# A change to a kernel

A Trainium2 kernel in raw Bass. Each change is traced through the code before it is run; then its result is given, and at the end why.

## The inputs

The reference program's inputs, by name, type and shape:

~~~text
L0_attn_x: float32 [2, 2048, 256]
L0_attn_ln1_w: float32 [256]
L0_attn_ln1_b: float32 [256]
L0_attn_ln2_w: float32 [256]
L0_attn_ln2_b: float32 [256]
L0_attn_in_proj_w: float32 [1024, 256]
L0_attn_conv_w: float32 [512, 1, 4]
L0_attn_conv_b: float32 [512]
L0_attn_x_proj_w: float32 [160, 512]
L0_attn_dt_proj_w: float32 [512, 128]
L0_attn_dt_proj_b: float32 [512]
L0_attn_A_log: float32 [512, 16]
L0_attn_D_skip: float32 [512]
L0_attn_out_proj_w: float32 [256, 512]
L0_attn_ff_proj_w: float32 [1024, 256]
L0_attn_ff_out_w: float32 [256, 512]
L0_ffn_router_w: float32 [256, 8]
L0_ffn_Wa: float32 [8, 256, 128]
L0_ffn_Wb: float32 [8, 128, 256]
~~~

## The kernel

This version passes the check below. Parts that the changes do not touch are left out, as marked.

~~~python
import math
from contextlib import ExitStack
import concourse.bass as bass
from concourse import mybir
B, L, DM, DI, S, TAPS, DTR, HID = 2, 2048, 256, 512, 16, 4, 128, 1024
NE, RANK = 8, 128
P = 128
T = 256
SUB = T // P
KM = DM // P
NJ = DI // P
NC = L // T
G = 4
NG = S // G
RINGG = 2
RB = 2
RC = 4
RA = 4
AHEAD = 2
CONV_SLOTS = {6: (1, 2), 7: (3,)}
SP_SLOT = 12
ADDED = (1, 4, 7, 9)
POOL_PRODUCTS = (7, 8, 10, 12)
F1 = HID // 2 // P
EPS = 1e-5
NORM_FLOOR = 1e-12
LIFT = 20
C_CONVW, C_CONVB, C_DTB, C_DSKIP, C_ALOG = 0, NJ * TAPS, NJ * TAPS + NJ, NJ * TAPS + 2 * NJ, NJ * TAPS + 3 * NJ
C_LN1W = C_ALOG + NJ * S
C_LN1B, C_LN2W, C_LN2B = C_LN1W + KM, C_LN1W + 2 * KM, C_LN1W + 3 * KM
NPAR = C_LN1W + 4 * KM
FRONT_UNITS = ["uT", "x0", "x1", "low", "bc", "dt0", "dt1", "z0", "z1"]
BACK_UNITS = ["op", "vT", "G0", "G1", "A0", "A1", "fo", "xeT", "rt", "wa0", "wa1", "cT", "wa2", "wa3"]
RING = 3
WB_BANK = 2
LINKS_FRONT = 2
LINKS_BACK = 2 + 2 + 9
def count(per_step, step, k):
    c, b = step
    value = c * (2 * per_step) + (per_step * b + k)
    return max(value, 0) if isinstance(value, int) else value
TAIL = 5
def is_first(step):
    return isinstance(step[0], int) and step == (0, 0)
def is_last(step):
    return isinstance(step[0], int) and step == (NC - 1, B - 1)
def prev(step):
    c, b = step
    return (c, 0) if b else (c - 1, 1)
def products(engine, k):
    on_pool = sum(s < k for s in POOL_PRODUCTS)
    return on_pool if engine == "pool" else k - on_pool
def sums(k):
    return k - sum(s < k for s in ADDED)
def drive(eng, front, main, back, tail):
    def step(before, now, after):
        for s in range(S):
            if now:
                main(s, now)
            if before and not is_first(before):
                tail(s, prev(before))
            if before:
                back(s, before)
            if after:
                front(s, after)
    step(None, None, (0, 0))
    step(None, (0, 0), (0, 1))
    step((0, 0), (0, 1), (1, 0))
    with eng.Fori(1, NC - 1) as c:
        step((c - 1, 1), (c, 0), (c, 1))
        step((c, 0), (c, 1), (c + 1, 0))
    step((NC - 2, 1), (NC - 1, 0), (NC - 1, 1))
    step((NC - 1, 0), (NC - 1, 1), None)
    step((NC - 1, 1), None, None)
    for s in range(TAIL):
        tail(s, (NC - 1, 1))
def mamba_moe(nc, x, params, w_in, w_x, w_dt, w_out, w_ff, w_fo, w_a, w_b, w_r, bc_scratch, cw_scratch, out):
    f32 = mybir.dt.float32
    ALU = mybir.AluOpType
    ACT = mybir.ActivationFunctionType
    X = mybir.AxisListType.X
    x_v = x.rearrange("b (c j p) d -> c b p j d", p=P, j=SUB)
    out_v = out.rearrange("b (c j p) d -> c b p j d", p=P, j=SUB)
    ctx = ExitStack()
    with ctx:
        def sb(name, shape):
            return ctx.enter_context(nc.sbuf_tensor(name, shape, f32))
        def sem(name):
            return ctx.enter_context(nc.semaphore(name))
        par = sb("par", [P, NPAR])
        w_in_sb = sb("w_in_sb", [P, KM, 2 * DI])
        w_x_sb = sb("w_x_sb", [P, NJ, DTR + 2 * S])
        w_dt_sb = sb("w_dt_sb", [P, DI])
        w_out_sb = sb("w_out_sb", [P, NJ, DM])
        w_ff_sb = sb("w_ff_sb", [P, KM, HID])
        w_fo_sb = sb("w_fo_sb", [P, F1, DM])
        w_a_sb = sb("w_a_sb", [P, KM, NE * RANK])
        w_b_sb = sb("w_b_sb", [P, NE, DM])
        w_r_sb = sb("w_r_sb", [P, KM, NE])
        ident = sb("ident", [P, P])
        earlier = sb("earlier", [P, NE, NE])
        neg_a = sb("neg_a", [P, NJ, S])
        exp_a = sb("exp_a", [P, NJ, S])
        eps_c = sb("eps_c", [P, 1])
        lift_c = sb("lift_c", [P, 1])
        xf = sb("xf", [P, SUB, DM])
        xn = sb("xn", [P, B, SUB, DM])
        un = sb("un", [P, SUB, DM])
        uT = sb("uT", [P, KM, T])
        xm = sb("xm", [P, B, NJ, TAPS - 1 + T])
        acc = sb("acc", [P, NJ, T])
        xc = sb("xc", [P, B, NJ, T])
        sz = sb("sz", [P, B, NJ, T])
        low = sb("low", [P, T])
        bc = sb("bc", [2 * S, T])
        sp_e = sb("sp_e", [P, NJ, T])
        sp_l = sb("sp_l", [P, NJ, T])
        dt = sb("dt", [P, B, NJ, T])
        u = sb("u", [P, B, NJ, T])
        bn = [sb(f"bn{k}", [P, SUB, 6]) for k in range(4)]
        mv = [sb(f"mv{k}", [P, SUB, 2]) for k in range(4)]
        lnv = [sb(f"lnv{k}", [P, SUB]) for k in range(4)]
        rstd = [sb(f"rstd{k}", [P, SUB]) for k in range(4)]
        pause = sb("pause", [P, 1])
        bB = sb("bB", [P, RINGG, G, T])
        bC = sb("bC", [P, RINGG, G, T])
        dA = sb("dA", [P, RA, NJ, T])
        bx = sb("bx", [P, RB, NJ, T])
        h = sb("h", [P, RB, NJ, T])
        hC = sb("hC", [P, RC, NJ, T])
        state = sb("state", [P, B, NJ, S])
        xb = sb("xb", [P, SUB, DM])
        yg = sb("yg", [P, NJ, T])
        x1 = sb("x1", [P, SUB, DM])
        nx = sb("nx", [P, SUB, DM])
        nT = sb("nT", [P, KM, T])
        hg = sb("hg", [P, F1, T])
        x2 = sb("x2", [P, SUB, DM])
        nrm = sb("nrm", [P, 3, SUB])
        lnn = sb("lnn", [P, SUB])
        rn = sb("rn", [P, SUB])
        lg = sb("lg", [P, SUB, NE])
        lgm = sb("lgm", [P, SUB, NE])
        mx = sb("mx", [P, SUB])
        pr = sb("pr", [P, SUB, NE])
        gt = sb("gt", [P, SUB, NE, NE])
        eq = sb("eq", [P, SUB, NE, NE])
        rank = sb("rank", [P, SUB, NE])
        psel = sb("psel", [P, SUB, NE])
        den = sb("den", [P, SUB])
        rden = sb("rden", [P, SUB])
        cw = sb("cw", [P, SUB, NE])
        cT = sb("cT", [NE, T])
        cbc = sb("cbc", [P, NE, T])
        psy = [ctx.enter_context(nc.psum_tensor(f"psy{i}", [P, 2, T], f32)) for i in range(2)]
        psf = [ctx.enter_context(nc.psum_tensor(f"psf{i}", [P, 2, T], f32)) for i in range(RING)]
        psb = [ctx.enter_context(nc.psum_tensor(f"psb{i}", [P, 2, T], f32)) for i in range(RING)]
        loaded = {k: sem(f"loaded_{k}") for k in ("par", "in", "x", "dt", "out", "ff", "fo", "a", "b", "r")}
        ident_zero, ident_ready = sem("ident_zero"), sem("ident_ready")
        earlier_one, earlier_ready = sem("earlier_one"), sem("earlier_ready")
        consts_ready, state_zero, halo_zero = sem("consts_ready"), sem("state_zero"), sem("halo_zero")
        a_exp, a_ready = sem("a_exp"), sem("a_ready")
        filled_f, filled_b = sem("filled_f"), sem("filled_b")
        wb_filled = sem("wb_filled")
        xf_loaded, xb_loaded = sem("xf_loaded"), sem("xb_loaded")
        stats = [sem(f"stats{k}") for k in range(4)]
        lnv_done = [sem(f"lnv_done{k}") for k in range(4)]
        rstd_done = [sem(f"rstd_done{k}") for k in range(4)]
        xn_done, un_done, uT_done = sem("xn_done"), sem("un_done"), sem("uT_done")
        halo_moved, xm_done = sem("halo_moved"), sem("xm_done")
        tap0_done, conv_tap = sem("tap0_done"), sem("conv_tap")
        z_copied, sz_done, xc_done = sem("z_copied"), sem("sz_done"), sem("xc_done")
        low_done, bc_done = sem("low_done"), sem("bc_done")
        bc_stored = sem("bc_stored")
        b_loaded = [sem(f"b_loaded{i}") for i in range(RINGG)]
        c_loaded = [sem(f"c_loaded{i}") for i in range(RINGG)]
        relu_done, sp_exp, sp_ln = sem("relu_done"), sem("sp_exp"), sem("sp_ln")
        sp_one, sp_masked = sem("sp_one"), sem("sp_masked")
        sp_back, sp_rest, sp_added = sem("sp_back"), sem("sp_rest"), sem("sp_added")
        dt_done, u_done = sem("dt_done"), sem("u_done")
        exp_done, scan_done = sem("exp_done"), sem("scan_done")
        bx_done = {"dve": sem("bx_dve_done"), "pool": sem("bx_pool_done")}
        hc_done, state_saved = sem("hc_done"), sem("state_saved")
        pair_added, y_summed = sem("pair_added"), sem("y_summed")
        y_skip, yg_done = sem("y_skip"), sem("yg_done")
        xn_copied = sem("xn_copied")
        x1_done, x1x_done = sem("x1_done"), sem("x1x_done")
        vn_done, vT_done = sem("vn_done"), sem("vT_done")
        gate_done, hg_done = sem("gate_done"), sem("hg_done")
        x2_done, xe_done, xeT_done = sem("x2_done"), sem("xe_done"), sem("xeT_done")
        nrm_done, lnn_done, rn_done = sem("nrm_done"), sem("lnn_done"), sem("rn_done")
        lgm_done, pr_done, cw_done, cT_done = sem("lgm_done"), sem("pr_done"), sem("cw_done"), sem("cT_done")
        cw_stored, cbc_loaded = sem("cw_stored"), sem("cbc_loaded")
        hE_done, fin_done, out_stored = sem("hE_done"), sem("fin_done"), sem("out_stored")
        front_chain, back_chain = sem("front_chain"), sem("back_chain")
        def pcol(col):
            return par[:, col:col + 1]
        def front_bank(name):
            return psf[FRONT_UNITS.index(name) % RING]
        def back_bank(name):
            return psb[BACK_UNITS.index(name) % RING]
        def front_use(name, m):
            return count(len(FRONT_UNITS), m, FRONT_UNITS.index(name) + 1)
        def back_use(name, m):
            return count(len(BACK_UNITS), m, BACK_UNITS.index(name) + 1)
        def front_use_before(name, m):
            return count(len(FRONT_UNITS), m, FRONT_UNITS.index(name) + 1 - len(FRONT_UNITS))
        def back_use_before(name, m):
            return count(len(BACK_UNITS), m, BACK_UNITS.index(name) + 1 - len(BACK_UNITS))
        def products_done(engine, m, k):
            turns, k = divmod(k, S)
            return count(products(engine, S), m, turns * products(engine, S) + products(engine, k))
        def sums_done(m, k):
            turns, k = divmod(k, S)
            return count(sums(S), m, turns * sums(S) + sums(k))
        block = ctx.enter_context(nc.Block())
        @block.sync
        def _(sp):
            def flat(w):
                return w[:, :, :].rearrange("p k m -> p (k m)") if len(w.shape) == 3 else w[:, :]
            sp.dma_start(par[:, :], params).then_inc(loaded["par"], 16)
            for key, dst, src in (("in", w_in_sb, w_in), ("x", w_x_sb, w_x), ("dt", w_dt_sb, w_dt)):
                sp.dma_start(flat(dst), src).then_inc(loaded[key], 16)
            late = [("out", w_out_sb, w_out), ("ff", w_ff_sb, w_ff), ("fo", w_fo_sb, w_fo), ("r", w_r_sb, w_r),
                    ("a", w_a_sb, w_a), ("b", w_b_sb, w_b)]
            def store_out(m):
                sp.wait_ge(fin_done, count(1, m, 1))
                sp.dma_start(out_v[m[0], m[1]], x2[:, :, :]).then_inc(out_stored, 16)
            def value(v):
                if not isinstance(v, int):
                    sp.compute_val(v)
                return v
            def readers(m, g):
                k = G * (g - RINGG + 1)
                return (value(products_done("dve", m, k)), value(products_done("pool", m, k)), value(count(S, m, k)))
            def load_group(m, g, read):
                by_dve, by_pool, by_hc = read
                sp.wait_ge(bx_done["dve"], by_dve)
                sp.wait_ge(bx_done["pool"], by_pool)
                sp.dma_start(bB[:, g % RINGG], bc_scratch[g * G:(g + 1) * G, :].partition_broadcast(P)
                             ).then_inc(b_loaded[g % RINGG], 16)
                sp.wait_ge(hc_done, by_hc)
                sp.dma_start(bC[:, g % RINGG], bc_scratch[S + g * G:S + (g + 1) * G, :].partition_broadcast(P)
                             ).then_inc(c_loaded[g % RINGG], 16)
            def front(s, m):
                if s == 10:
                    spread, read = value(count(16 * NG // RINGG, m, 0)), value(count(1, m, 1))
                    for i in range(RINGG):
                        sp.wait_ge(b_loaded[i], spread)
                        sp.wait_ge(c_loaded[i], spread)
                    sp.wait_ge(bc_done, read)
                    sp.dma_start(bc_scratch, bc[:, :]).then_inc(bc_stored, 16)
                if s == 11:
                    stored, read = value(count(16, m, 16)), readers(m, 0)
                    sp.wait_ge(bc_stored, stored)
                    load_group(m, 0, read)
                if s == 15 and is_first(m):
                    for key, dst, src in late:
                        sp.dma_start(flat(dst), src).then_inc(loaded[key], 16)
            def main(s, n):
                if s in (0, 4, 8):
                    load_group(n, 1 + s // 4, readers(n, 1 + s // 4))
            def tail(s, m):
                if s == 4:
                    store_out(m)
            def back(s, m):
                if s == 13:
                    before, ready = value(count(16, m, 0)), value(count(1, m, 1))
                    stored, used = value(count(16, m, 16)), value(count(1, m, 0))
                    sp.wait_ge(cbc_loaded, before)
                    sp.wait_ge(cT_done, ready)
                    sp.dma_start(cw_scratch, cT[:, :]).then_inc(cw_stored, 16)
                    sp.wait_ge(cw_stored, stored)
                    sp.wait_ge(wb_filled, used)
                    sp.dma_start(cbc[:, :, :], cw_scratch.partition_broadcast(P)).then_inc(cbc_loaded, 16)
            drive(sp, front, main, back, tail)
            sp.wait_ge(out_stored, 16 * B * NC)
        @block.gpsimd
        def _(pool):
            nc.gpsimd.memset(ident[:, :], 0.0).then_inc(ident_zero, 1)
            pool.wait_ge(ident_zero, 1)
            nc.gpsimd.affine_select(out=ident[:, :], in_=ident[:, :], compare_op=ALU.not_equal, fill=1.0,
                                    base=0, pattern=[[-1, P]], channel_multiplier=1).then_inc(ident_ready, 1)
            nc.gpsimd.memset(earlier[:, :, :], 1.0).then_inc(earlier_one, 1)
            pool.wait_ge(earlier_one, 1)
            nc.gpsimd.affine_select(out=earlier[:, :, :], in_=earlier[:, :, :], compare_op=ALU.is_gt, fill=0.0,
                                    base=0, pattern=[[1, NE], [-1, NE]], channel_multiplier=0
                                    ).then_inc(earlier_ready, 1)
            nc.gpsimd.memset(state[:, :, :, :], 0.0).then_inc(state_zero, 1)
            nc.gpsimd.memset(xm[:, :, :, :], 0.0).then_inc(halo_zero, 1)
            pool.wait_ge(state_zero, 1)
            pool.wait_ge(halo_zero, 1)
            def front(s, m):
                b = m[1]
                if s == SP_SLOT:
                    pool.wait_ge(sp_back, count(1, m, 1))
                    nc.gpsimd.tensor_tensor(sp_e[:, :, :], sp_e[:, :, :], acc[:, :, :], ALU.subtract
                                            ).then_inc(sp_rest, 1)
                    pool.wait_ge(sp_rest, count(1, m, 1))
                    nc.gpsimd.tensor_tensor(dt[:, b], dt[:, b], sp_e[:, :, :], ALU.add).then_inc(sp_added, 1)
                if s == 13:
                    pool.wait_ge(dt_done, count(1, m, 1))
                    nc.gpsimd.tensor_tensor(u[:, b], dt[:, b], xc[:, b], ALU.mult).then_inc(u_done, 1)
            def product(s, n):
                r, g = s % RB, s // G
                if s == POOL_PRODUCTS[0]:
                    pool.wait_ge(u_done, count(1, n, 1))
                pool.wait_ge(b_loaded[g % RINGG], count(16 * NG // RINGG, n, 16 * (g // RINGG + 1)))
                pool.wait_ge(scan_done, count(S, n, s + 1 - RB))
                nc.gpsimd.tensor_tensor(bx[:, r], u[:, n[1]],
                                        bB[:, g % RINGG, s % G:s % G + 1, :].to_broadcast([P, NJ, T]),
                                        ALU.mult).then_inc(bx_done["pool"], 1)
            def main(s, n):
                b, r, g = n[1], s % RB, s // G
                if s + 1 in POOL_PRODUCTS:
                    product(s + 1, n)
                pool.wait_ge(scan_done, count(S, n, s + 1))
                if s % G == 0:
                    pool.wait_ge(c_loaded[g % RINGG], count(16 * NG // RINGG, n, 16 * (g // RINGG + 1)))
                pool.wait_ge(y_summed, sums_done(n, s + 1 - RC))
                nc.gpsimd.tensor_tensor(hC[:, s % RC], h[:, r],
                                        bC[:, g % RINGG, s % G:s % G + 1, :].to_broadcast([P, NJ, T]),
                                        ALU.mult).then_inc(hc_done, 1)
                if s - 1 in ADDED:
                    pool.wait_ge(hc_done, count(S, n, s + 1))
                    nc.gpsimd.tensor_tensor(hC[:, s % RC], hC[:, s % RC], hC[:, (s - 1) % RC], ALU.add
                                            ).then_inc(pair_added, 1)
                nc.gpsimd.tensor_copy(state[:, b, :, s:s + 1], h[:, r, :, T - 1:T]).then_inc(state_saved, 1)
            def back(s, m):
                if s == 0:
                    pool.wait_ge(y_skip, count(1, m, 1))
                    pool.wait_ge(sz_done, count(1, m, 1))
                    nc.gpsimd.tensor_tensor(yg[:, :, :], yg[:, :, :], sz[:, m[1]], ALU.mult).then_inc(yg_done, 1)
                if s == 3:
                    pool.wait_ge(xb_loaded, count(16, m, 16))
                    pool.wait_ge(x1_done, count(1, m, 1))
                    nc.gpsimd.tensor_tensor(xb[:, :, :], x1[:, :, :], xb[:, :, :], ALU.add).then_inc(x1x_done, 1)
            drive(pool, front, main, back, lambda s, m: None)
        @block.scalar
        def _(act):
            def load_xf(m):
                act.wait_ge(xn_done, count(1, m, 0))
                act.dma_start(xf[:, :, :], x_v[m[0], m[1]]).then_inc(xf_loaded, 16)
            load_xf((0, 0))
            act.wait_ge(loaded["par"], 16)
            act.wait_ge(consts_ready, 2)
            nc.scalar.preload_act_table_set("natural_log_exp_and_others")
            nc.scalar.activation(exp_a[:, :, :], par[:, C_ALOG:C_ALOG + NJ * S].rearrange("p (j s) -> p j s", s=S),
                                 ACT.Exp).then_inc(a_exp, 1)
            def inv_std(k, m):
                act.wait_ge(stats[k], count(1, m, 1))
                nc.scalar.activation(lnv[k][:, :], mv[k][:, :, 1], ACT.Ln, bias=eps_c[:, :]).then_inc(lnv_done[k], 1)
                act.wait_ge(lnv_done[k], count(1, m, 1))
                nc.scalar.activation(rstd[k][:, :], lnv[k][:, :], ACT.Exp, scale=-0.5).then_inc(rstd_done[k], 1)
            def use_log_exp():
                nc.scalar.preload_act_table_set("natural_log_exp_and_others")
            def front(s, m):
                b = m[1]
                if s == 0 and not is_first(m):
                    load_xf(m)
                if s == 1:
                    inv_std(0, m)
                if s == 2:
                    inv_std(1, m)
                if s == 3:
                    if is_first(m):
                        act.wait_ge(halo_zero, 1)
                    act.wait_ge(conv_tap, count(NJ * (TAPS - 1), m, -NJ * (TAPS - 1)))
                    nc.scalar.activation(xm[:, b, :, 0:TAPS - 1], xm[:, b, :, T:T + TAPS - 1], ACT.Copy
                                         ).then_inc(halo_moved, 1)
                    ps = front_bank("uT")
                    act.wait_ge(filled_f, front_use("uT", m))
                    nc.scalar.activation(uT[:, 0, :], ps[:, 0, :], ACT.Identity, scale=pcol(C_LN1W), bias=pcol(C_LN1B))
                    nc.scalar.activation(uT[:, 1, :], ps[:, 1, :], ACT.Identity, scale=pcol(C_LN1W + 1),
                                         bias=pcol(C_LN1B + 1)).then_inc(uT_done, 1)
                if s == 4:
                    act.wait_ge(halo_moved, count(1, m, 1))
                    act.wait_ge(sp_rest, count(1, m, 0))
                    act.wait_ge(sp_masked, count(1, m, 0))
                    for i in range(2):
                        ps = front_bank(f"x{i}")
                        act.wait_ge(filled_f, front_use(f"x{i}", m))
                        for k in range(2):
                            j = 2 * i + k
                            nc.scalar.activation(acc[:, j, :], ps[:, k, :], ACT.Identity,
                                                 scale=pcol(C_CONVW + j * TAPS + TAPS - 1), bias=pcol(C_CONVB + j)
                                                 ).then_inc(tap0_done, 1)
                        nc.scalar.activation(xm[:, b, 2 * i:2 * i + 2, TAPS - 1:], ps[:, :, :], ACT.Copy
                                             ).then_inc(xm_done, 1)
                if s == 7:
                    act.wait_ge(y_skip, count(1, m, -1))
                    act.wait_ge(conv_tap, count(NJ * (TAPS - 1), m, NJ * (TAPS - 1)))
                    nc.scalar.activation(xc[:, b, :, :], acc[:, :, :], ACT.Silu).then_inc(xc_done, 1)
                if s == 8 and is_first(m):
                    use_log_exp()
                if s == 9:
                    ps = front_bank("low")
                    act.wait_ge(filled_f, front_use("low", m))
                    nc.scalar.activation(low[:, :], ps[:, 0, :], ACT.Copy).then_inc(low_done, 1)
                    ps = front_bank("bc")
                    act.wait_ge(filled_f, front_use("bc", m))
                    act.wait_ge(bc_stored, count(16, m, 0))
                    nc.scalar.activation(bc[:, :], ps[0:2 * S, 0, :], ACT.Copy).then_inc(bc_done, 1)
                if s == 10:
                    act.wait_ge(scan_done, count(S, m, -S))
                    act.wait_ge(sp_added, count(1, m, 0))
                    for i in range(2):
                        ps = front_bank(f"dt{i}")
                        act.wait_ge(filled_f, front_use(f"dt{i}", m))
                        for k in range(2):
                            j = 2 * i + k
                            nc.scalar.activation(sp_e[:, j, :], ps[:, k, :], ACT.Abs, bias=pcol(C_DTB + j))
                            last = nc.scalar.activation(dt[:, b, j, :], ps[:, k, :], ACT.Relu, bias=pcol(C_DTB + j))
                        last.then_inc(relu_done, 1)
                if s == 11:
                    act.wait_ge(relu_done, count(2, m, 2))
                    nc.scalar.activation(sp_e[:, :, :], sp_e[:, :, :], ACT.Exp, scale=-1.0).then_inc(sp_exp, 1)
                if s == 15:
                    act.wait_ge(dt_done, count(1, m, 1))
                    if is_first(m):
                        act.wait_ge(a_ready, 1)
                    decay(0, m)
                if s in (14, 15):
                    i = s - 14
                    ps = front_bank(f"z{i}")
                    act.wait_ge(filled_f, front_use(f"z{i}", m))
                    act.wait_ge(yg_done, count(1, m, -1))
                    nc.scalar.activation(sz[:, b, 2 * i:2 * i + 2, :], ps[:, :, :], ACT.Copy).then_inc(z_copied, 1)
                if s == SP_SLOT:
                    nc.scalar.preload_act_table_set("natural_log")
                    act.wait_ge(sp_one, count(1, m, 1))
                    nc.scalar.activation(sp_l[:, :, :], sp_l[:, :, :], ACT.Ln).then_inc(sp_ln, 1)
                    use_log_exp()
            def decay(s, n):
                act.wait_ge(scan_done, count(S, n, s + 1 - RA))
                for j in range(NJ):
                    last = nc.scalar.activation(dA[:, s % RA, j, :], dt[:, n[1], j, :], ACT.Exp,
                                                scale=neg_a[:, j, s:s + 1])
                last.then_inc(exp_done, 1)
            def main(s, n):
                if s == 8:
                    use_log_exp()
                for k in range(1, AHEAD + 1) if s == 0 else (s + AHEAD,):
                    if k < S:
                        decay(k, n)
                if s == 7:
                    act.wait_ge(z_copied, count(2, n, 2))
                    nc.scalar.activation(sz[:, n[1]], sz[:, n[1]], ACT.Silu).then_inc(sz_done, 1)
            def back(s, m):
                if s == 0:
                    act.wait_ge(x2_done, count(1, m, 0))
                    act.dma_start(xb[:, :, :], x_v[m[0], m[1]]).then_inc(xb_loaded, 16)
                    act.wait_ge(x1x_done, count(1, m, 0))
                    nc.scalar.activation(x1[:, :, :], xn[:, m[1]], ACT.Copy).then_inc(xn_copied, 1)
                if s == 3:
                    inv_std(2, m)
                if s == 4:
                    ps = back_bank("vT")
                    act.wait_ge(filled_b, back_use("vT", m))
                    nc.scalar.activation(nT[:, 0, :], ps[:, 0, :], ACT.Identity, scale=pcol(C_LN2W), bias=pcol(C_LN2B))
                    nc.scalar.activation(nT[:, 1, :], ps[:, 1, :], ACT.Identity, scale=pcol(C_LN2W + 1),
                                         bias=pcol(C_LN2B + 1)).then_inc(vT_done, 1)
                if s == 7:
                    act.wait_ge(filled_b, back_use_before("fo", m))
                    for i in range(2):
                        ps = back_bank(f"G{i}")
                        act.wait_ge(filled_b, back_use(f"G{i}", m))
                        nc.scalar.activation(hg[:, 2 * i:2 * i + 2, :], ps[:, :, :], ACT.Silu).then_inc(gate_done, 1)
                if s == 8 and is_last(m):
                    use_log_exp()
                if s == 9:
                    inv_std(3, m)
                if s == 10:
                    act.wait_ge(nrm_done, count(1, m, 1))
                    nc.scalar.activation(lnn[:, :], nrm[:, 2, :], ACT.Ln, scale=float(2 ** LIFT)).then_inc(lnn_done, 1)
                    act.wait_ge(lnn_done, count(1, m, 1))
                    nc.scalar.activation(rn[:, :], lnn[:, :], ACT.Exp, scale=-0.5, bias=lift_c[:, :]).then_inc(rn_done, 1)
                    ps = back_bank("xeT")
                    act.wait_ge(filled_b, back_use("xeT", m))
                    nc.scalar.activation(nT[:, :, :], ps[:, :, :], ACT.Copy).then_inc(xeT_done, 1)
                if s == 11:
                    act.wait_ge(lgm_done, count(1, m, 1))
                    nc.scalar.activation(pr[:, :, :], lgm[:, :, :], ACT.Exp).then_inc(pr_done, 1)
                if s == 13:
                    ps = back_bank("cT")
                    act.wait_ge(filled_b, back_use("cT", m))
                    act.wait_ge(cw_stored, count(16, m, 0))
                    nc.scalar.activation(cT[:, :], ps[0:NE].rearrange("p k t -> p (k t)")[:, 0:T], ACT.Copy
                                         ).then_inc(cT_done, 1)
            drive(act, front, main, back, lambda s, m: None)
        @block.vector
        def _(dve):
            nc.vector.memset(eps_c[:, :], EPS).then_inc(consts_ready, 1)
            nc.vector.memset(lift_c[:, :], 0.5 * LIFT * math.log(2.0)).then_inc(consts_ready, 1)
            dve.wait_ge(loaded["par"], 16)
            dve.wait_ge(a_exp, 1)
            nc.vector.tensor_scalar(neg_a[:, :, :], exp_a[:, :, :], -1.0, None, ALU.mult).then_inc(a_ready, 1)
            dve.wait_ge(state_zero, 1)
            links = {"f": 0, "b": 0}
            def link(which, m, ins):
                chain, per = (front_chain, LINKS_FRONT) if which == "f" else (back_chain, LINKS_BACK)
                links[which] = links[which] % per + 1
                ins.then_inc(chain, 1)
                dve.wait_ge(chain, count(per, m, links[which]))
            def norm_stats(k, src, which, m):
                for j in range(SUB):
                    last = nc.vector.bn_stats(bn[k][:, j, :], src[:, j, :])
                link(which, m, last)
                nc.vector.memset(pause[:, :], 0.0)
                for j in range(SUB):
                    last = nc.vector.bn_aggr(mv[k][:, j, :], bn[k][:, j, :])
                last.then_inc(stats[k], 1)
            def normalise(k, dst, src, done, m):
                dve.wait_ge(rstd_done[k], count(1, m, 1))
                for j in range(SUB):
                    last = nc.vector.tensor_scalar(dst[:, j, :], src[:, j, :], mv[k][:, j, 0:1], rstd[k][:, j:j + 1],
                                                   ALU.subtract, ALU.mult)
                last.then_inc(done, 1)
            def front(s, m):
                b = m[1]
                if s == 1:
                    dve.wait_ge(xf_loaded, count(16, m, 16))
                    norm_stats(0, xf, "f", m)
                if s == 2:
                    dve.wait_ge(xn_copied, count(1, m, -1))
                    normalise(0, xn[:, b], xf, xn_done, m)
                    dve.wait_ge(xn_done, count(1, m, 1))
                    norm_stats(1, xn[:, b], "f", m)
                if s == 3:
                    dve.wait_ge(filled_f, front_use_before("uT", m))
                    normalise(1, un, xn[:, b], un_done, m)
                if s in CONV_SLOTS:
                    if s == min(CONV_SLOTS):
                        dve.wait_ge(xm_done, count(2, m, 2))
                        dve.wait_ge(tap0_done, count(NJ, m, NJ))
                    for tap in CONV_SLOTS[s]:
                        k = TAPS - 1 - tap
                        for j in range(NJ):
                            if tap > 1:
                                dve.wait_ge(conv_tap, count(NJ * (TAPS - 1), m, (tap - 2) * NJ + j + 1))
                            nc.vector.scalar_tensor_tensor(out=acc[:, j, :], in0=xm[:, b, j, k:k + T],
                                                           scalar=pcol(C_CONVW + j * TAPS + k), in1=acc[:, j, :],
                                                           op0=ALU.mult, op1=ALU.add).then_inc(conv_tap, 1)
                if s == SP_SLOT:
                    dve.wait_ge(sp_exp, count(1, m, 1))
                    nc.vector.tensor_scalar(sp_l[:, :, :], sp_e[:, :, :], 1.0, None, ALU.add).then_inc(sp_one, 1)
                    dve.wait_ge(xc_done, count(1, m, 1))
                    nc.vector.tensor_scalar(acc[:, :, :], sp_e[:, :, :], 1.0, -1.0, ALU.add, ALU.add
                                            ).then_inc(sp_back, 1)
                if s == 13:
                    dve.wait_ge(sp_ln, count(1, m, 1))
                    dve.wait_ge(sp_back, count(1, m, 1))
                    nc.vector.scalar_tensor_tensor(out=sp_l[:, :, :], in0=acc[:, :, :], scalar=0.0, in1=sp_l[:, :, :],
                                                   op0=ALU.is_gt, op1=ALU.mult).then_inc(sp_masked, 1)
                    dve.wait_ge(sp_masked, count(1, m, 1))
                    dve.wait_ge(sp_added, count(1, m, 1))
                    nc.vector.tensor_tensor(dt[:, b], dt[:, b], sp_l[:, :, :], ALU.add).then_inc(dt_done, 1)
                if s == 15:
                    dve.wait_ge(u_done, count(1, m, 1))
                    product(0, m)
            def product(s, n):
                b, r, g = n[1], s % RB, s // G
                dve.wait_ge(b_loaded[g % RINGG], count(16 * NG // RINGG, n, 16 * (g // RINGG + 1)))
                dve.wait_ge(scan_done, count(S, n, s + 1 - RB))
                nc.vector.tensor_tensor(bx[:, r], u[:, b],
                                        bB[:, g % RINGG, s % G:s % G + 1, :].to_broadcast([P, NJ, T]),
                                        ALU.mult).then_inc(bx_done["dve"], 1)
            def main(s, n):
                b, r = n[1], s % RB
                if s + 1 < S and s + 1 not in POOL_PRODUCTS:
                    product(s + 1, n)
                maker = "pool" if s in POOL_PRODUCTS else "dve"
                dve.wait_ge(bx_done[maker], products_done(maker, n, s + 1))
                dve.wait_ge(exp_done, count(S, n, s + 1))
                dve.wait_ge(hc_done, count(S, n, s + 1 - RB))
                dve.wait_ge(state_saved, count(S, n, s + 1 - RB))
                for j in range(NJ):
                    last = nc.vector.tensor_tensor_scan(h[:, r, j, :], dA[:, s % RA, j, :], bx[:, r, j, :],
                                                        state[:, b, j, s:s + 1], ALU.mult, ALU.add)
                last.then_inc(scan_done, 1)
            def weigh(i, m):
                ps = back_bank(f"wa{i}")
                dve.wait_ge(filled_b, back_use(f"wa{i}", m))
                if i == 0:
                    dve.wait_ge(cbc_loaded, count(16, m, 16))
                nc.vector.tensor_tensor(cbc[:, 2 * i:2 * i + 2, :], cbc[:, 2 * i:2 * i + 2, :], ps[:, :, :],
                                        ALU.mult).then_inc(hE_done, 1)
            def tail(s, m):
                if s in (0, 1, 2):
                    weigh(1 + s, m)
                if s == 4:
                    dve.wait_ge(wb_filled, count(1, m, 1))
                    nc.vector.tensor_tensor(x2[:, :, :], x2[:, :, :], psb[WB_BANK][:, :, :], ALU.add
                                            ).then_inc(fin_done, 1)
            def back(s, m):
                b = m[1]
                if s == 0:
                    dve.wait_ge(y_summed, sums_done(m, S))
                    dve.wait_ge(filled_b, back_use_before("op", m))
                    for j in range(NJ):
                        last = nc.vector.scalar_tensor_tensor(out=yg[:, j, :], in0=xc[:, b, j, :],
                                                              scalar=pcol(C_DSKIP + j), in1=psy[j // 2][:, j % 2, :],
                                                              op0=ALU.mult, op1=ALU.add)
                    last.then_inc(y_skip, 1)
                if s == 3:
                    ps = back_bank("op")
                    dve.wait_ge(filled_b, back_use("op", m))
                    dve.wait_ge(xn_copied, count(1, m, 1))
                    nc.vector.tensor_tensor(x1[:, :, :], x1[:, :, :], ps[:, :, :], ALU.add).then_inc(x1_done, 1)
                    dve.wait_ge(x1_done, count(1, m, 1))
                    norm_stats(2, x1, "b", m)
# ... lines 612 to 621 left out
                if s == 9:
# ... lines 623 to 625 left out
                    dve.wait_ge(out_stored, count(16, m, 0))
                    nc.vector.tensor_tensor(x2[:, :, :], xb[:, :, :], ps[:, :, :], ALU.add).then_inc(x2_done, 1)
                    dve.wait_ge(x2_done, count(1, m, 1))
                    norm_stats(3, x2, "b", m)
                if s == 10:
# ... lines 631 to 634 left out
                    link("b", m, nc.vector.tensor_tensor(nrm[:, 1, :], nrm[:, 0, :], rstd[3][:, :], ALU.mult))
                    nc.vector.tensor_scalar(nrm[:, 2, :], nrm[:, 1, :], NORM_FLOOR * NORM_FLOOR, None, ALU.max
                                            ).then_inc(nrm_done, 1)
                if s == 11:
# ... lines 639 to 641 left out
                    for j in range(SUB):
                        last = nc.vector.tensor_scalar(lg[:, j, :], ps[:, 0, j * NE:(j + 1) * NE], rn[:, j:j + 1], None,
                                                       ALU.mult)
                    link("b", m, last)
# ... lines 646 to 648 left out
                if s == 12:
# ... lines 650 to 656 left out
                    link("b", m, nc.vector.tensor_tensor(eq[:, :, :, :], eq[:, :, :, :],
                                                         earlier[:, :, :].unsqueeze(1).to_broadcast([P, SUB, NE, NE]),
                                                         ALU.mult))
                    link("b", m, nc.vector.tensor_tensor(gt[:, :, :, :], gt[:, :, :, :], eq[:, :, :, :], ALU.add))
                    link("b", m, nc.vector.reduce_sum(rank[:, :, :], gt[:, :, :, :], X))
                    link("b", m, nc.vector.scalar_tensor_tensor(out=psel[:, :, :], in0=rank[:, :, :], scalar=1.5,
# ... lines 663 to 672 left out
        def _(pe):
            mm = nc.tensor.matmul
            pe.wait_ge(ident_ready, 1)
            def transposes(dst, src):
                for k in range(KM):
                    for j in range(SUB):
                        last = nc.tensor.transpose(dst[:, k, j * P:(j + 1) * P], src[:, j, k * P:(k + 1) * P], ident[:, :])
                return last
            def project(dst, w, rhs, kt, cols):
                for i, c in enumerate(cols):
                    for k in range(kt):
                        last = mm(dst[:, i, :], w[:, k, c:c + P], rhs[:, k, :], start=k == 0, stop=k == kt - 1)
                return last
            def project_tokens(dst, lhs, w, kt, halves=range(SUB)):
                for j in halves:
                    for k in range(kt):
                        last = mm(dst[:, j, :], lhs[:, k, j * P:(j + 1) * P], w[:, k, :], start=k == 0, stop=k == kt - 1)
                return last
            def first(m, key):
                if is_first(m):
                    pe.wait_ge(loaded[key], 16)
            def front(s, m):
# ... lines 695 to 700 left out
                if s == 4:
                    first(m, "in")
                    pe.wait_ge(z_copied, count(2, m, 0))
                    pe.wait_ge(uT_done, count(1, m, 1))
                    for i in range(2):
# ... lines 706 to 747 left out
            def main(s, n):
                if s > 0:
                    sum_states(s - 1, n)
                if s == S - 1:
                    sum_states(s, n)
            def back(s, m):
                if s == 1:
                    first(m, "out")
                    pe.wait_ge(hE_done, count(NE // 2, m, -1))
                    pe.wait_ge(yg_done, count(1, m, 1))
                    project_tokens(back_bank("op"), yg, w_out_sb, NJ).then_inc(filled_b, 1)
                if s == 4:
                    pe.wait_ge(hE_done, count(NE // 2, m, 0))
                    pe.wait_ge(vn_done, count(1, m, 1))
                    transposes(back_bank("vT"), nx).then_inc(filled_b, 1)
                if s == 5:
                    first(m, "ff")
                    pe.wait_ge(fin_done, count(1, m, 0))
                    pe.wait_ge(vT_done, count(1, m, 1))
                    project(back_bank("G0"), w_ff_sb, nT, KM, [HID // 2, HID // 2 + P]).then_inc(filled_b, 1)
                if s == 6:
                    pe.wait_ge(x1_done, count(1, m, 1))
                    project(back_bank("G1"), w_ff_sb, nT, KM, [HID // 2 + 2 * P, HID // 2 + 3 * P]).then_inc(filled_b, 1)
                if s == 7:
                    project(back_bank("A0"), w_ff_sb, nT, KM, [0, P]).then_inc(filled_b, 1)
                    pe.wait_ge(gate_done, count(2, m, 1))
                    project(back_bank("A1"), w_ff_sb, nT, KM, [2 * P, 3 * P]).then_inc(filled_b, 1)
                if s == 8:
                    first(m, "fo")
                    pe.wait_ge(gate_done, count(2, m, 2))
                    pe.wait_ge(hg_done, count(2, m, 2))
                    project_tokens(back_bank("fo"), hg, w_fo_sb, F1).then_inc(filled_b, 1)
                if s == 10:
                    pe.wait_ge(xe_done, count(1, m, 1))
                    transposes(back_bank("xeT"), nx).then_inc(filled_b, 1)
                    first(m, "r")
                    pe.wait_ge(xeT_done, count(1, m, 1))
                    ps = back_bank("rt")
                    for j in range(SUB):
                        for k in range(KM):
                            last = mm(ps[:, 0, j * NE:(j + 1) * NE], nT[:, k, j * P:(j + 1) * P], w_r_sb[:, k, :],
                                      start=k == 0, stop=k == KM - 1)
                    last.then_inc(filled_b, 1)
                if s == 11:
                    first(m, "a")
                    pe.wait_ge(x2_done, count(1, m, 1))
                    low_rank(0, m)
                if s == 12:
                    low_rank(1, m)
                if s == 13:
                    pe.wait_ge(cw_done, count(1, m, 1))
                    ps = back_bank("cT")
                    for j in range(SUB):
                        last = nc.tensor.transpose(ps[0:NE, 0, j * P:(j + 1) * P], cw[:, j, :], ident[:, :])
                    last.then_inc(filled_b, 1)
            def low_rank(i, m):
                project(back_bank(f"wa{i}"), w_a_sb, nT, KM, [2 * i * RANK, (2 * i + 1) * RANK]).then_inc(filled_b, 1)
# ... lines 805 to 818 left out
def kernel(**inputs):
# ... lines 820 to 822 left out
    def get(name):
        return np.asarray(inputs[name])
    def tiles(w):
        k, m = w.shape
        return np.ascontiguousarray(w.reshape(k // P, P, m).transpose(1, 0, 2).reshape(P, -1))
    def columns(v):
        return tiles(v.reshape(v.shape[0], -1))
# ... lines 830 to 849 left out
    aps = {k: nc.dram_tensor(f"in_{k}", a.shape, f32, kind="ExternalInput").ap() for k, a in arrays.items()}
    bc_scratch = nc.dram_tensor("bc_scratch", (2 * S, T), f32, kind="Internal").ap()
    cw_scratch = nc.dram_tensor("cw_scratch", (NE, T), f32, kind="Internal").ap()
    out = nc.dram_tensor("out_0", (B, L, DM), f32, kind="ExternalOutput").ap()
# ... lines 854 to 858 left out
~~~

## The check

Each version is built for the chip and then run in the instruction-level simulator with its race detector on. The run must end, and the outputs must be finite and agree with the reference within bounds. A version can fail by a data race, a semaphore race, a deadlock, NaN or inf, wrong values, a read of memory that it has not written, or a refusal by the build. The simulator fills memory that was never written with NaN and refuses most reads of bytes that still belong to an earlier tile. The race detector takes semaphore waits and drains, with what follows from them, as order. Queue order serves between TensorE's matmuls and transposes, except in the row-tile case below; on another engine it does not order a compute instruction's write after an earlier compute instruction's read, whatever the distance. It also counts as data races, when nothing orders them, two engines on one PSUM bank and 32-partition quadrant, reads included; two matmuls from different row tiles of one tiling mode into one bank and quadrant; and two Pool instructions in which different Q7 cores both read or both write the same 16 partitions, the cores being counted from each operand's start partition. A wait on an engine's compute instruction covers its earlier compute instructions. Most reads of SBUF or PSUM bytes last written under another tensor's name are refused, padding included.

## Change 1, to the kernel above

~~~diff
--- before.py
+++ after.py
@@ -18,9 +18,10 @@
 RA = 4
 AHEAD = 2
 CONV_SLOTS = {6: (1, 2), 7: (3,)}
-SP_SLOT = 12
+MASK_SLOT = 12
+SP_SLOT = 11
 ADDED = (1, 4, 7, 9)
-POOL_PRODUCTS = (7, 8, 10, 12)
+POOL_PRODUCTS = (7, 8, 10)
 F1 = HID // 2 // P
 EPS = 1e-5
 NORM_FLOOR = 1e-12
@@ -103,6 +104,7 @@
         exp_a = sb("exp_a", [P, NJ, S])
         eps_c = sb("eps_c", [P, 1])
         lift_c = sb("lift_c", [P, 1])
+        one_c = sb("one_c", [P, 1])
         xf = sb("xf", [P, SUB, DM])
         xn = sb("xn", [P, B, SUB, DM])
         un = sb("un", [P, SUB, DM])
@@ -175,7 +177,7 @@
         b_loaded = [sem(f"b_loaded{i}") for i in range(RINGG)]
         c_loaded = [sem(f"c_loaded{i}") for i in range(RINGG)]
         relu_done, sp_exp, sp_ln = sem("relu_done"), sem("sp_exp"), sem("sp_ln")
-        sp_one, sp_masked = sem("sp_one"), sem("sp_masked")
+        sp_masked = sem("sp_masked")
         sp_back, sp_rest, sp_added = sem("sp_back"), sem("sp_rest"), sem("sp_added")
         dt_done, u_done = sem("dt_done"), sem("u_done")
         exp_done, scan_done = sem("exp_done"), sem("scan_done")
@@ -294,6 +296,7 @@
                 b = m[1]
                 if s == SP_SLOT:
                     pool.wait_ge(sp_back, count(1, m, 1))
+                    pool.wait_ge(sp_ln, count(1, m, 1))
                     nc.gpsimd.tensor_tensor(sp_e[:, :, :], sp_e[:, :, :], acc[:, :, :], ALU.subtract
                                             ).then_inc(sp_rest, 1)
                     pool.wait_ge(sp_rest, count(1, m, 1))
@@ -343,7 +346,7 @@
                 act.dma_start(xf[:, :, :], x_v[m[0], m[1]]).then_inc(xf_loaded, 16)
             load_xf((0, 0))
             act.wait_ge(loaded["par"], 16)
-            act.wait_ge(consts_ready, 2)
+            act.wait_ge(consts_ready, 3)
             nc.scalar.preload_act_table_set("natural_log_exp_and_others")
             nc.scalar.activation(exp_a[:, :, :], par[:, C_ALOG:C_ALOG + NJ * S].rearrange("p (j s) -> p j s", s=S),
                                  ACT.Exp).then_inc(a_exp, 1)
@@ -397,11 +400,11 @@
                     ps = front_bank("low")
                     act.wait_ge(filled_f, front_use("low", m))
                     nc.scalar.activation(low[:, :], ps[:, 0, :], ACT.Copy).then_inc(low_done, 1)
+                if s == 10:
                     ps = front_bank("bc")
                     act.wait_ge(filled_f, front_use("bc", m))
                     act.wait_ge(bc_stored, count(16, m, 0))
                     nc.scalar.activation(bc[:, :], ps[0:2 * S, 0, :], ACT.Copy).then_inc(bc_done, 1)
-                if s == 10:
                     act.wait_ge(scan_done, count(S, m, -S))
                     act.wait_ge(sp_added, count(1, m, 0))
                     for i in range(2):
@@ -426,10 +429,11 @@
                     act.wait_ge(filled_f, front_use(f"z{i}", m))
                     act.wait_ge(yg_done, count(1, m, -1))
                     nc.scalar.activation(sz[:, b, 2 * i:2 * i + 2, :], ps[:, :, :], ACT.Copy).then_inc(z_copied, 1)
-                if s == SP_SLOT:
+                if s == 11:
                     nc.scalar.preload_act_table_set("natural_log")
-                    act.wait_ge(sp_one, count(1, m, 1))
-                    nc.scalar.activation(sp_l[:, :, :], sp_l[:, :, :], ACT.Ln).then_inc(sp_ln, 1)
+                    act.wait_ge(sp_exp, count(1, m, 1))
+                    act.wait_ge(dt_done, count(1, m, 0))
+                    nc.scalar.activation(sp_l[:, :, :], sp_e[:, :, :], ACT.Ln, bias=one_c[:, :]).then_inc(sp_ln, 1)
                     use_log_exp()
             def decay(s, n):
                 act.wait_ge(scan_done, count(S, n, s + 1 - RA))
@@ -439,13 +443,12 @@
                 last.then_inc(exp_done, 1)
             def main(s, n):
                 if s == 8:
+                    act.wait_ge(z_copied, count(2, n, 2))
+                    nc.scalar.activation(sz[:, n[1]], sz[:, n[1]], ACT.Silu).then_inc(sz_done, 1)
                     use_log_exp()
                 for k in range(1, AHEAD + 1) if s == 0 else (s + AHEAD,):
                     if k < S:
                         decay(k, n)
-                if s == 7:
-                    act.wait_ge(z_copied, count(2, n, 2))
-                    nc.scalar.activation(sz[:, n[1]], sz[:, n[1]], ACT.Silu).then_inc(sz_done, 1)
             def back(s, m):
                 if s == 0:
                     act.wait_ge(x2_done, count(1, m, 0))
@@ -492,6 +495,7 @@
         def _(dve):
             nc.vector.memset(eps_c[:, :], EPS).then_inc(consts_ready, 1)
             nc.vector.memset(lift_c[:, :], 0.5 * LIFT * math.log(2.0)).then_inc(consts_ready, 1)
+            nc.vector.memset(one_c[:, :], 1.0).then_inc(consts_ready, 1)
             dve.wait_ge(loaded["par"], 16)
             dve.wait_ge(a_exp, 1)
             nc.vector.tensor_scalar(neg_a[:, :, :], exp_a[:, :, :], -1.0, None, ALU.mult).then_inc(a_ready, 1)
@@ -543,11 +547,10 @@
                                                            op0=ALU.mult, op1=ALU.add).then_inc(conv_tap, 1)
                 if s == SP_SLOT:
                     dve.wait_ge(sp_exp, count(1, m, 1))
-                    nc.vector.tensor_scalar(sp_l[:, :, :], sp_e[:, :, :], 1.0, None, ALU.add).then_inc(sp_one, 1)
                     dve.wait_ge(xc_done, count(1, m, 1))
                     nc.vector.tensor_scalar(acc[:, :, :], sp_e[:, :, :], 1.0, -1.0, ALU.add, ALU.add
                                             ).then_inc(sp_back, 1)
-                if s == 13:
+                if s == MASK_SLOT:
                     dve.wait_ge(sp_ln, count(1, m, 1))
                     dve.wait_ge(sp_back, count(1, m, 1))
                     nc.vector.scalar_tensor_tensor(out=sp_l[:, :, :], in0=acc[:, :, :], scalar=0.0, in1=sp_l[:, :, :],
~~~

### Trace

**Step 1. The hunks in order.**
- Constants: `SP_SLOT` 12→11, new `MASK_SLOT = 12`, and `POOL_PRODUCTS` loses 12, so product 12 moves to Vector. This touches `bx_done["dve"|"pool"]`.
- New buffer `one_c` [P,1]. Semaphore `sp_one` goes.
- Pool front: slot 11, added wait on `sp_ln` before the in-place write of `sp_e`.
- Scalar: `consts_ready` target 2→3.
- Scalar front: the `bc` copy (PSUM bank psf[1], `bc_stored`, `bc_done`) moves from slot 9 to 10.
- Scalar front: Ln at slot 11, reading `sp_e` with bias `one_c`, writing `sp_l`; waits `sp_exp` and the earlier `dt_done`.
- Scalar main: the `sz` Silu moves from slot 7 after decay to slot 8 before `use_log_exp()`.
- Vector: third memset; `sp_l = sp_e + 1` removed; `sp_back` at slot 11; mask and dt sum at slot 12.

**Step 2. Product counts.** Pool now makes 3 per step and Vector 13. `products_done` derives both from `POOL_PRODUCTS`, with no literal left behind. For `readers(m, 0)`, k = -4 and divmod gives (-1, 12). Vector: -13 + 9 = -4, so products 12 to 15 may be outstanding; Pool: -3 + 3 = 0. Group 2 (8 to 11), the last reader of `bB` slot 0, is therefore finished. For g = 1, k = 0 and every product of the previous step is done, group 3 included. For g = 3, k = 8: Vector 7, Pool 1 (product 7), which is group 1. In step (0,0) the negative values clamp to 0. In the loop, step (c,1) adds 13 once and c adds 26. Program order on Vector stays monotone: product 15 in main(14), the next step's product 0 in front(15). The counts agree.

**Step 3. Is product 12 on Vector ordered?** It sits in main(11), r = 0, g = 3. It waits `b_loaded[1]` at 32 for the first step, the second load of that slot, issued by Sync in main(8). That load needs products through 7, all from earlier slots. It waits `scan_done` 11, so scan 10 has read `bx[:, 0]`, and scan 10 had itself waited for Pool's product 10. `u` is covered by `u_done`, taken in Vector's front(15) before product 0. The rewrite of `u[:, b]` two steps later follows Pool's wait on a later `dt_done`. Scan 12 picks maker "dve" with the matching count. No gap.

**Step 4. `sp_e` hazards.** Scalar's Exp increments `sp_exp`. Ln (Scalar) and the `sp_back` instruction (Vector) both wait on it and only read. Pool overwrites `sp_e` after `sp_back` and the new `pool.wait_ge(sp_ln, count(1, m, 1))`, so both readers are done. The next step's Abs waits `sp_added` at count(1, m, 0), which follows `sp_rest`, hence both readers too.

**Step 5. `sp_l` hazards.** The removed Vector write was its first writer; Ln now writes the whole tile before the mask reads it after `sp_ln`. Can Ln overwrite values still used by the previous step's sum? Its line `act.wait_ge(dt_done, count(1, m, 0))` is 0 for step (0,0), 1 for (0,1), 31 for the last, and the previous dt sum comes after the previous mask. That closes both reader and writer.

**Step 6. `acc` and `dt`.** `sp_back` writes `acc` after `xc_done`. Pool reads it after `sp_back`, as does the mask. Scalar's slot 4 rewrite waits `sp_rest` and `sp_masked`. The dt sum waits `sp_added` and `sp_masked`; the Pool sum reads Relu's output, covered through `sp_exp`, which waited for both `relu_done` increments. `u` at slot 13 waits `dt_done`. The lost `sp_one` wait carried Vector progress to Scalar: later Scalar work has its own waits, `scan_done` in decay and `dt_done` at slot 15.

**Step 7. Can slot 11 deadlock?** Vector front(11) needs `sp_exp`. Scalar reaches it after decay(13) (`scan_done` 10), `pr` (`lgm_done`, from Vector back(11), which is earlier than Vector front(11)) and Exp. Ln needs only `sp_exp` and an old `dt_done`. Pool front(11) follows its main(11), which needs scan 11, already issued in Vector main(11). Scan 12 needs hC 10 and its state copy, from Pool main(10). Vector front(12) waits `sp_added`, which depends on nothing after Vector front(11). The chain ends in every engine.

**Step 8. The moved `bc` copy.** Bank psf[1] is next used by z0, since dt0 takes psf[2] and dt1 psf[0]. The PE front lines for z0 and dt are left out, so their waits are not judged. Within Scalar the copy still precedes Relu, so a later PE wait on `bc_done` or `relu_done` covers it. Sync's slot 10 waits `bc_done` and Scalar's bc waits `filled_f` and, of Sync, only the previous `bc_stored`, so no printed cycle forms. The copy now lies behind Scalar back(10), which needs PE back(10)'s xeT; only a `bc_done` wait in PE before that point would close a cycle, and none is printed.

**Step 9. `sz` and tables.** `z_copied` was incremented in the previous step's slots 14 and 15, and Pool reads `sz` in the next step's back(0) behind `sz_done`. Silu at main(8) follows the Silus of slot 7 and comes before `use_log_exp()`, so decay(10) has the exp set. The last main step also executes this. Ln runs between "natural_log" and `use_log_exp()`, after Exp. The Trainium skill's ScalarE page gives `func(scale * in + bias)` with a [128,1] bias as legal. So ln(1 + e) equals the former value, and the mask on (e + 1) - 1 is unchanged.

**Step 10. `one_c`, constants and space.** Vector memsets it to 1.0 and Scalar waits for three increments before any work, so the first read finds written bytes. Space: weights and constants 11826 floats, front buffers and statistics 16489, the scan set 16512, back buffers 4608, router 368, `cT` and `cbc` 2304. That is 52107 floats, 208428 bytes, against about 212992. `one_c` adds 4 bytes, 32 if padded, and small-tensor padding is a few hundred. It fits.

**Step 11. Forecast.** No printed line yields a fault. The riskiest new access is Ln's write of `sp_l`, closed by the wait on the previous `dt_done`; its read of `sp_e` is closed by Pool's wait on `sp_ln`. The remaining doubt is PE's unseen use of `bc_done`. The version should pass.

Verdict before the run: it passes the check (chance of passing: 88 in 100).

### Result

The version passed the check.

## Why change 1 passed

A near version failed with a data race:

~~~text
RaceCondition: Single-core race (core 0)
WRITE(sp_e) without proper synchronization with prior op READ(sp_e) which is Activation instruction #28, but this WRITE is only synchronized with Activation instructions through #27.
Prior Instruction I-1184 : ACT Activation wait:S[dt_done]>=0 out=[dt.float32@sp_l_set:[[1024, 128], [1, 1024]]] in=[dt.float32@sp_e_set:[[1024, 128], [1, 1024]], dt.float32@one_c_set:[[1, 128], [1, 1]], 1, 0] func=ActivationFunctionType.Ln  update:S[sp_ln]++1
[cut]
~~~

From that version to this one:

~~~diff
--- before.py
+++ after.py
@@ -297,4 +297,5 @@
                 if s == SP_SLOT:
                     pool.wait_ge(sp_back, count(1, m, 1))
+                    pool.wait_ge(sp_ln, count(1, m, 1))
                     nc.gpsimd.tensor_tensor(sp_e[:, :, :], sp_e[:, :, :], acc[:, :, :], ALU.subtract
                                             ).then_inc(sp_rest, 1)
~~~

The easiest place to break is Pool's in-place subtraction into `sp_e`. In the kernel before the change, Ln read and wrote only `sp_l`. Apart from Pool and Scalar's own in-place Exp, which `sp_exp` orders before them, the readers of `sp_e` were two Vector instructions, the one ending in `sp_one` and then the one ending in `sp_back`. Pool's wait on `sp_back` covered both.

The change makes Scalar's Ln read `sp_e` directly. `sp_back` still waits on `sp_exp`, so it carries Scalar's progress only as far as Exp, which comes before Ln. The near version kept that single Pool wait. Its message names a WRITE of `sp_e` against the READ by the Ln (`in=` `sp_e_set`, bias `one_c_set`), "only synchronized with Activation instructions through #27", while Ln is #28. #27 is likely the Exp, since `sp_exp` is what `sp_back` waits for. The writer is likely Pool's subtraction, because the added line guards exactly that instruction.

`pool.wait_ge(sp_ln, count(1, m, 1))` orders the read before the write. The rule comes from the message and the check: a write needs a semaphore path from every earlier reader on another engine. The skill's overview page agrees that the engines are independent and synchronise only through semaphores.

On a chip. No chip run of this version is shown, and a pass in the simulator leaves that open.

The trace in hindsight. The forecast was right. Step 4 decided it, naming both readers of `sp_e` and the two waits that cover them.

False: step 5, "31 for the last"; with `NC` = 8 the last step's target is 15. Step 10, "11826 floats"; the sum is 11830, so "52107 floats, 208428 bytes" should be 52111 and 208444. Step 10, "before any work"; `load_xf((0, 0))` is issued before that wait.

Step 7 placed the `lgm_done` increment in Vector's slot 11, which rests on left-out lines. Step 8 left PE's use of `bc_done` open; the pass shows that the moved `bc` copy neither deadlocks nor races in the simulator.

To carry over. When a removed intermediate step makes another engine read a buffer directly, check that each later write of that buffer is ordered after the new reader's completion, directly or through other waits, and not only after the old reader.
